# Ordering the vector engine's first message phase after the lane-row stores that read the shared one-hot buffer

A Trainium2 kernel in raw Bass, reviewed for correctness before it was run.

## The reference

~~~python
import numpy as np
import jax
import jax.numpy as jnp
def _softmax(x, axis=-1):
    return jax.nn.softmax(x, axis=axis)
def _gelu(x):
    return jax.nn.gelu(x, approximate=True)
def _silu(x):
    return jax.nn.silu(x)
def _sigmoid(x):
    return jax.nn.sigmoid(x)
def _layernorm(x, axis=-1, eps=1e-05):
    m = jnp.mean(x, axis=axis, keepdims=True)
    v = jnp.var(x, axis=axis, keepdims=True)
    return (x - m) / jnp.sqrt(v + eps)
def _scatter_add(tgt, idx, src, axis=0):
    return tgt.at[idx].add(src)
def _segment_sum(src, seg, n):
    return jax.ops.segment_sum(src, seg, n)
kernel_name = 'mk_gnn_resnorm_d4_gnn_r32_6e6a53'
def setup_inputs(seed: int=0):
    np.random.seed(seed)
    _w = jnp.asarray
    def _rec_inputs():
        import jax
        import jax.numpy as jnp
        _gk = jax.random.key(seed)
        x = -0.0009044 + 1 * jax.random.normal(jax.random.fold_in(_gk, 1), (3125, 16), jnp.float32)
        _s = jax.random.randint(jax.random.fold_in(_gk, 2), (50000,), 0, 3125, jnp.int32)
        _d = jax.random.randint(jax.random.fold_in(_gk, 3), (50000,), 0, 3125, jnp.int32)
        _loop = jnp.arange(3125, dtype=jnp.int32)
        src = jnp.concatenate([_s, _d, _loop])
        dst = jnp.concatenate([_d, _s, _loop])
        _o = jnp.argsort(dst, stable=True)
        src = src[_o]
        dst = dst[_o]
        edge_attr_16 = 0.000189758 + 1.00013 * jax.random.normal(jax.random.fold_in(_gk, 13), (103125, 16), jnp.float32)
        edge_attr_8 = -5.3897e-05 + 0.999841 * jax.random.normal(jax.random.fold_in(_gk, 14), (103125, 8), jnp.float32)
        edge_type_230 = jax.random.randint(jax.random.fold_in(_gk, 16), (103125,), 0, 230, jnp.int32)
        edge_type_8 = jax.random.randint(jax.random.fold_in(_gk, 17), (103125,), 0, 8, jnp.int32)
        node_vec1 = -0.00472126 + 0.997171 * jax.random.normal(jax.random.fold_in(_gk, 18), (3125, 1), jnp.float32)
        return (x, src, dst, edge_attr_16, edge_attr_8, edge_type_230, edge_type_8, node_vec1)
    x, src, dst, edge_attr_16, edge_attr_8, edge_type_230, edge_type_8, node_vec1 = _rec_inputs()
    def _L0_gnn_setup():
        import jax, jax.numpy as jnp
        import numpy as np
        N_NODES = 3125
        N_EDGES = 100000
        D_FEAT = 16
        key = jax.random.key(seed)
        k1, k2, k3 = jax.random.split(key, 3)
        x = jax.random.normal(k1, (N_NODES, D_FEAT), dtype=jnp.float32)
        edge_index = jax.random.randint(k2, (2, N_EDGES), 0, N_NODES, dtype=jnp.int64)
        edge_attr = jax.random.normal(k3, (N_EDGES, D_FEAT), dtype=jnp.float32)
        return {'x': x, 'edge_index': edge_index, 'edge_attr': edge_attr}
    _L0_gnn_all = _L0_gnn_setup()
    _L0_gnn_in = {k: v for k, v in _L0_gnn_all.items() if k in ()}
    del _L0_gnn_all
    def _L1_gnn_setup():
        import jax, jax.numpy as jnp
        import numpy as np
        N_NODES = 3125
        N_EDGES = 100000
        NUM_REL = 8
        def _rgcn_layer(x, src, dst, edge_type, W, root, bias):
            out = x @ root + bias
            x_src = x[src]
            for r in range(W.shape[0]):
                mask = (edge_type == r).astype(x.dtype)
                s = jax.ops.segment_sum(x_src * mask[:, None], dst, num_segments=x.shape[0])
                cnt = jax.ops.segment_sum(mask, dst, num_segments=x.shape[0])
                agg = s / jnp.clip(cnt, 1.0)[:, None]
                out = out + agg @ W[r]
            return out
        key = jax.random.key(seed)
        ks = jax.random.split(key, 9)
        x = jax.random.normal(ks[0], (N_NODES, 16), dtype=jnp.float32)
        edge_index = jax.random.randint(ks[1], (2, N_EDGES), 0, N_NODES, dtype=jnp.int32)
        edge_type = jax.random.randint(ks[2], (N_EDGES,), 0, NUM_REL, dtype=jnp.int32)
        s1 = 1.0 / np.sqrt(16.0)
        s2 = 1.0 / np.sqrt(32.0)
        W1 = jax.random.normal(ks[3], (NUM_REL, 16, 32), dtype=jnp.float32) * s1
        root1 = jax.random.normal(ks[4], (16, 32), dtype=jnp.float32) * s1
        b1 = jnp.zeros((32,), dtype=jnp.float32)
        W2 = jax.random.normal(ks[5], (NUM_REL, 32, 16), dtype=jnp.float32) * s2
        root2 = jax.random.normal(ks[6], (32, 16), dtype=jnp.float32) * s2
        b2 = jnp.zeros((16,), dtype=jnp.float32)
        return {'x': x, 'edge_index': edge_index, 'edge_type': edge_type, 'W1': W1, 'root1': root1, 'b1': b1, 'W2': W2, 'root2': root2, 'b2': b2}
    _L1_gnn_all = _L1_gnn_setup()
    _L1_gnn_in = {k: v for k, v in _L1_gnn_all.items() if k in ('W1', 'root1', 'b1', 'W2', 'root2', 'b2')}
    del _L1_gnn_all
    def _L2_gnn_setup():
        import jax, jax.numpy as jnp
        import numpy as np
        C = 0.01
        EPS = 1e-06
        MIN_NORM = 1e-10
        BALL_EPS = 1e-05
        def _norm(x):
            return jnp.sqrt(jnp.clip(jnp.sum(x * x, axis=-1, keepdims=True), MIN_NORM))
        def log_map_zero(x, c):
            sc = jnp.sqrt(c)
            n = _norm(x)
            return jnp.arctanh(jnp.clip(sc * n, -1.0 + BALL_EPS, 1.0 - BALL_EPS)) * x / (sc * n)
        def exp_map_zero(v, c):
            sc = jnp.sqrt(c)
            n = _norm(v)
            return jnp.tanh(sc * n) * v / (sc * n)
        def project_to_ball(x, c):
            n = _norm(x)
            maxn = (1.0 - BALL_EPS) / jnp.sqrt(c)
            return jnp.where(n > maxn, x * (maxn / n), x)
        def mobius_add(x, y, c):
            x2 = jnp.sum(x * x, axis=-1, keepdims=True)
            y2 = jnp.sum(y * y, axis=-1, keepdims=True)
            xy = jnp.sum(x * y, axis=-1, keepdims=True)
            num = (1.0 + 2.0 * c * xy + c * y2) * x + (1.0 - c * x2) * y
            den = 1.0 + 2.0 * c * xy + c * c * x2 * y2
            return num / jnp.clip(den, MIN_NORM)
        N, E, R, D = (50000, 12500, 230, 16)
        key = jax.random.key(seed)
        ks = jax.random.split(key, 8)
        h_hyper = project_to_ball(0.1 * jax.random.normal(ks[0], (N, D), dtype=jnp.float32), C)
        node_norm = jax.random.uniform(ks[1], (N, 1), dtype=jnp.float32)
        xav = float(np.sqrt(2.0 / (D + D)))
        rel_weight = xav * jax.random.normal(ks[2], (R, D, D), dtype=jnp.float32)
        loop_weight = xav * jax.random.normal(ks[3], (D, D), dtype=jnp.float32)
        rel_emb = 0.1 * jax.random.normal(ks[4], (R, D), dtype=jnp.float32)
        src = jax.random.randint(ks[5], (E,), 0, N, dtype=jnp.int32)
        dst = jax.random.randint(ks[6], (E,), 0, N, dtype=jnp.int32)
        etype = jax.random.randint(ks[7], (E,), 0, R, dtype=jnp.int32)
        return {'h_hyper': h_hyper, 'node_norm': node_norm, 'rel_weight': rel_weight, 'loop_weight': loop_weight, 'rel_emb': rel_emb, 'src': src, 'dst': dst, 'etype': etype}
    _L2_gnn_all = _L2_gnn_setup()
    _L2_gnn_in = {k: v for k, v in _L2_gnn_all.items() if k in ('rel_weight', 'loop_weight', 'rel_emb')}
    del _L2_gnn_all
    def _L3_gnn_setup():
        import jax, jax.numpy as jnp
        import numpy as np
        N_NODES = 3125
        N_EDGES = 100000
        D_NODE = 16
        D_EDGE = 8
        D_HIDDEN = 16
        key = jax.random.key(seed)
        ks = jax.random.split(key, 8)
        node_features = jax.random.normal(ks[0], (N_NODES, D_NODE), dtype=jnp.float32)
        edge_attr_e3nn = jax.random.normal(ks[1], (N_EDGES, D_EDGE), dtype=jnp.float32)
        node_attr_scalar_raw = jax.random.normal(ks[2], (N_NODES, 1), dtype=jnp.float32)
        W_msg_tp = jax.random.normal(ks[3], (D_NODE, D_EDGE, D_HIDDEN), dtype=jnp.float32)
        W_msg_lin = jax.random.normal(ks[4], (D_HIDDEN, D_HIDDEN), dtype=jnp.float32)
        W_upd_tp = jax.random.normal(ks[5], (D_NODE, D_HIDDEN, D_HIDDEN), dtype=jnp.float32)
        W_upd_lin = jax.random.normal(ks[6], (D_HIDDEN, D_NODE), dtype=jnp.float32)
        edge_index = jax.random.randint(ks[7], (2, N_EDGES), 0, N_NODES, dtype=jnp.int64)
        return {'node_features': node_features, 'edge_attr_e3nn': edge_attr_e3nn, 'node_attr_scalar_raw': node_attr_scalar_raw, 'W_msg_tp': W_msg_tp, 'W_msg_lin': W_msg_lin, 'W_upd_tp': W_upd_tp, 'W_upd_lin': W_upd_lin, 'edge_index': edge_index}
    _L3_gnn_all = _L3_gnn_setup()
    _L3_gnn_in = {k: v for k, v in _L3_gnn_all.items() if k in ('W_msg_tp', 'W_msg_lin', 'W_upd_tp', 'W_upd_lin')}
    del _L3_gnn_all
    return {'x': x, 'src': src, 'dst': dst, 'edge_attr_16': edge_attr_16, 'edge_attr_8': edge_attr_8, 'edge_type_230': edge_type_230, 'edge_type_8': edge_type_8, 'node_vec1': node_vec1, 'L1_gnn_W1': _L1_gnn_in['W1'], 'L1_gnn_root1': _L1_gnn_in['root1'], 'L1_gnn_b1': _L1_gnn_in['b1'], 'L1_gnn_W2': _L1_gnn_in['W2'], 'L1_gnn_root2': _L1_gnn_in['root2'], 'L1_gnn_b2': _L1_gnn_in['b2'], 'L2_gnn_rel_weight': _L2_gnn_in['rel_weight'], 'L2_gnn_loop_weight': _L2_gnn_in['loop_weight'], 'L2_gnn_rel_emb': _L2_gnn_in['rel_emb'], 'L3_gnn_W_msg_tp': _L3_gnn_in['W_msg_tp'], 'L3_gnn_W_msg_lin': _L3_gnn_in['W_msg_lin'], 'L3_gnn_W_upd_tp': _L3_gnn_in['W_upd_tp'], 'L3_gnn_W_upd_lin': _L3_gnn_in['W_upd_lin']}
def reference(x, src, dst, edge_attr_16, edge_attr_8, edge_type_230, edge_type_8, node_vec1, L1_gnn_W1, L1_gnn_root1, L1_gnn_b1, L1_gnn_W2, L1_gnn_root2, L1_gnn_b2, L2_gnn_rel_weight, L2_gnn_loop_weight, L2_gnn_rel_emb, L3_gnn_W_msg_tp, L3_gnn_W_msg_lin, L3_gnn_W_upd_tp, L3_gnn_W_upd_lin):
    import jax
    import jax.numpy as jnp
    def _L0_gnn_ref(x, edge_index, edge_attr):
        import jax, jax.numpy as jnp
        import numpy as np
        N_NODES = 3125
        N_EDGES = 100000
        D_FEAT = 16
        nb_node = x.shape[0]
        dst = edge_index[1]
        sums = jax.ops.segment_sum(edge_attr, dst, num_segments=nb_node)
        counts = jax.ops.segment_sum(jnp.ones((edge_attr.shape[0],), dtype=edge_attr.dtype), dst, num_segments=nb_node)
        denom = jnp.where(counts > 0, counts, jnp.ones_like(counts))
        return sums / denom[:, None]
    def _L1_gnn_ref(x, edge_index, edge_type, W1, root1, b1, W2, root2, b2):
        import jax, jax.numpy as jnp
        import numpy as np
        N_NODES = 3125
        N_EDGES = 100000
        NUM_REL = 8
        def _rgcn_layer(x, src, dst, edge_type, W, root, bias):
            out = x @ root + bias
            x_src = x[src]
            for r in range(W.shape[0]):
                mask = (edge_type == r).astype(x.dtype)
                s = jax.ops.segment_sum(x_src * mask[:, None], dst, num_segments=x.shape[0])
                cnt = jax.ops.segment_sum(mask, dst, num_segments=x.shape[0])
                agg = s / jnp.clip(cnt, 1.0)[:, None]
                out = out + agg @ W[r]
            return out
        src, dst = (edge_index[0], edge_index[1])
        h = _rgcn_layer(x, src, dst, edge_type, W1, root1, b1)
        h = jax.nn.relu(h)
        h = _rgcn_layer(h, src, dst, edge_type, W2, root2, b2)
        return h
    def _L2_gnn_ref(h_hyper, node_norm, rel_weight, loop_weight, rel_emb, src, dst, etype):
        import jax, jax.numpy as jnp
        import numpy as np
        C = 0.01
        EPS = 1e-06
        MIN_NORM = 1e-10
        BALL_EPS = 1e-05
        def _norm(x):
            return jnp.sqrt(jnp.clip(jnp.sum(x * x, axis=-1, keepdims=True), MIN_NORM))
        def log_map_zero(x, c):
            sc = jnp.sqrt(c)
            n = _norm(x)
            return jnp.arctanh(jnp.clip(sc * n, -1.0 + BALL_EPS, 1.0 - BALL_EPS)) * x / (sc * n)
        def exp_map_zero(v, c):
            sc = jnp.sqrt(c)
            n = _norm(v)
            return jnp.tanh(sc * n) * v / (sc * n)
        def project_to_ball(x, c):
            n = _norm(x)
            maxn = (1.0 - BALL_EPS) / jnp.sqrt(c)
            return jnp.where(n > maxn, x * (maxn / n), x)
        def mobius_add(x, y, c):
            x2 = jnp.sum(x * x, axis=-1, keepdims=True)
            y2 = jnp.sum(y * y, axis=-1, keepdims=True)
            xy = jnp.sum(x * y, axis=-1, keepdims=True)
            num = (1.0 + 2.0 * c * xy + c * y2) * x + (1.0 - c * x2) * y
            den = 1.0 + 2.0 * c * xy + c * c * x2 * y2
            return num / jnp.clip(den, MIN_NORM)
        c = C
        N = h_hyper.shape[0]
        h_tan = log_map_zero(h_hyper, c)
        msg_tan = jnp.einsum('ei,eio->eo', h_tan[src], rel_weight[etype])
        msg_tan = msg_tan + rel_emb[etype]
        msg = exp_map_zero(msg_tan, c)
        en = node_norm[dst, 0]
        norm_sum = jax.ops.segment_sum(en, dst, num_segments=N)
        w = en / (norm_sum[dst] + EPS)
        lam = 2.0 / (1.0 - c * jnp.sum(msg * msg, axis=-1) + EPS)
        wl = w * lam
        numer = jax.ops.segment_sum(wl[:, None] * msg, dst, num_segments=N)
        denom = jax.ops.segment_sum(wl, dst, num_segments=N) + EPS
        h_agg = project_to_ball(numer / denom[:, None], c)
        loop_hyp = exp_map_zero(h_tan @ loop_weight, c)
        h_new = mobius_add(h_agg, loop_hyp, c)
        return h_new
    def _L3_gnn_ref(node_features, edge_attr_e3nn, node_attr_scalar_raw, W_msg_tp, W_msg_lin, W_upd_tp, W_upd_lin, edge_index):
        import jax, jax.numpy as jnp
        import numpy as np
        N_NODES = 3125
        N_EDGES = 100000
        D_NODE = 16
        D_EDGE = 8
        D_HIDDEN = 16
        n_nodes = node_features.shape[0]
        row = edge_index[0]
        col = edge_index[1]
        norm_msg_tp = 1.0 / np.float32(np.sqrt(D_NODE * D_EDGE))
        norm_upd_tp = 1.0 / np.float32(np.sqrt(D_NODE * D_HIDDEN))
        norm_lin = 1.0 / np.float32(np.sqrt(D_HIDDEN))
        x_j = node_features[col]
        m = jnp.einsum('ei,ej,ijh->eh', x_j, edge_attr_e3nn, W_msg_tp) * norm_msg_tp
        m = jax.nn.silu(m)
        m = m @ W_msg_lin * norm_lin
        agg = jax.ops.segment_sum(m, row, num_segments=n_nodes)
        u = jnp.einsum('ni,nh,ihk->nk', node_features, agg, W_upd_tp) * norm_upd_tp
        u = jax.nn.silu(u)
        u = u @ W_upd_lin * norm_lin
        return node_features + u
    edge_index = jnp.stack([src, dst])
    deg = jnp.maximum(jax.ops.segment_sum(jnp.ones(dst.shape, jnp.float32), dst, num_segments=3125), 1.0)
    deg_isqrt = deg ** (-0.5)
    x = _layernorm(x + _L0_gnn_ref(x, edge_index, edge_attr_16), axis=-1)
    x = _layernorm(x + _L1_gnn_ref(x, edge_index, edge_type_8, L1_gnn_W1, L1_gnn_root1, L1_gnn_b1, L1_gnn_W2, L1_gnn_root2, L1_gnn_b2), axis=-1)
    x = _layernorm(x + _L2_gnn_ref(x, deg_isqrt[:, None], L2_gnn_rel_weight, L2_gnn_loop_weight, L2_gnn_rel_emb, src, dst, edge_type_230), axis=-1)
    x = _layernorm(x + _L3_gnn_ref(x, edge_attr_8, node_vec1, L3_gnn_W_msg_tp, L3_gnn_W_msg_lin, L3_gnn_W_upd_tp, L3_gnn_W_upd_lin, edge_index), axis=-1)
    return x
_drawn_inputs = setup_inputs
def setup_inputs(seed=0):
    import zlib
    import numpy as np
    out = dict(_drawn_inputs(seed))
    spreads = {'L1_gnn_b1': (0.0, 0.1), 'L1_gnn_b2': (0.0, 0.1)}
    factors = {'L2_gnn_rel_emb': 3.4}
    for name, (base, spread) in spreads.items():
        noise = np.random.default_rng([zlib.crc32(name.encode()), seed]).standard_normal(out[name].shape)
        drawn = base * np.exp(spread * noise) if base else spread * noise
        out[name] = jnp.asarray(drawn.astype(out[name].dtype))
    for name, factor in factors.items():
        out[name] = (out[name] * factor).astype(out[name].dtype)
    return out
~~~

## The kernel before

This version failed with a data race:

~~~text
RaceCondition: Single-core race (core 0)
WRITE(hot_lane) without proper synchronization with prior op READ(hot_lane) that updates lane_rows_stored to 16, but this WRITE only waited on lane_rows_stored >= 0. The prior op is SDMA packets on HWDGE queue of SP (qSPDynamicHW) engines 0,1,2,3,4,5,6,7,8,9,10,11,12,13,14,15 (#23 on engine 0).
Prior Instruction I-77 :  SP DMACopy wait:S[lane_rows_ready]>=1 out=[dt.bfloat16@lane_rows_l1a_set:[[806, 128], [1, 806]]] in=[dt.bfloat16@hot_lane_set+3224:[[6656, 128], [1, 806]]] queue=qSPDynamicHW mode=Copy oob_is_err=True cce_op=AluOpType.bypass single_packet=False ant_dge_precooked=True  update:S[lane_rows_stored]+=16
Current Instruction I-1312 : DVE TensorTensor out=[dt.float32@hot_lane_set:[[3328, 128], [1, 1664]]] in=[dt.float32@count_set:[[256, 128], [0, 13], [1, 128]], dt.float32@dst_key_set:[[806, 128], [1, 13], [0, 128]]] op=AluOpType.is_equal  update:S[messages_ready_l0]++1
~~~

Parts that the change does not touch are left out, as marked.

~~~python
from contextlib import ExitStack
import concourse.bass as bass
from concourse import mybir
F32 = mybir.dt.float32
BF16 = mybir.dt.bfloat16
I32 = mybir.dt.int32
ALU = mybir.AluOpType
ACT = mybir.ActivationFunctionType
AX_X = mybir.AxisListType.X
RMAX = bass.bass_isa.ReduceOp.max
P = 128
N_NODES = 3125
N_EDGES = 103125
NW = -(-N_NODES // P)
T = -(-N_EDGES // P)
G = 13
NG = T // G
assert T % G == 0 and NG % 2 == 0
ON_CHIP = {"l1a": 5, "l3": 2}
MAX_ON = max(ON_CHIP.values())
RUN = 3
RUNS = -(-G // RUN)
D = 16
# ... lines 24 to 27 left out
BANK = 512
WIDE = NW * R1 * D
BN = P // R1
NB = P * NW // BN
BW = P // BN
F = D + 1
BANK_B = BANK // F - 1
BANKS_B = -(-NB // BANK_B)
SUMS_B = BANKS_B * BANK_B
SHIFT = P - BN
MOVE = SUMS_B * F
TAB = R2 * D
CH = (TAB + D) // 8
LAST_TAB = TAB - 7 * CH
K1 = D + 1
KX = 3 * K1
KS = 2 * KX
C = 0.01
EPS = 1e-6
MIN_NORM = 1e-10
BALL_EPS = 1e-5
LN_EPS = 1e-5
MAXN = (1.0 - BALL_EPS) / 0.1
SMALL_ATANH = 0.2
SUB = [(0, 7), (7, G)]
def build(nc, x, dst, src, dst_flat, src_flat, tile_first, attr16, attr8, rel230, rel8, w1, root1, b1, w2, root2, b2,
          relw, loopw, relemb, wmsg, wmlin, wupd, wulin, out):
    x_table = nc.dram_tensor("x_table", [P * NW, D], F32, kind="Internal").ap()
    y_table = nc.dram_tensor("y_table", [P * NW * R1, D], F32, kind="Internal").ap()
    t_table = nc.dram_tensor("t_table", [P * NW * R2, D], F32, kind="Internal").ap()
    z_table = nc.dram_tensor("z_table", [P * NW, D], F32, kind="Internal").ap()
    lane_rows = {ph: nc.dram_tensor(f"lane_rows_{ph}", [P, T], BF16, kind="Internal").ap() for ph in ON_CHIP}
    ctx = ExitStack()
    with ctx:
        def sb(name, shape, dt=F32):
            return ctx.enter_context(nc.sbuf_tensor(name, shape, dt))
        def sem(name):
            return ctx.enter_context(nc.semaphore(name))
# ... lines 66 to 122 left out
        acc = ctx.enter_context(nc.psum_tensor("acc", [P, 7 * BANK], F32))
        misc = ctx.enter_context(nc.psum_tensor("misc", [P, BANK], F32))
# ... lines 125 to 186 left out
        PH = ("l0", "l1a", "l1b", "l2", "l3")
# ... lines 188 to 209 left out
        s_lanes = sem("lane_rows_ready")
        s_lstored = sem("lane_rows_stored")
        s_xpart = sem("feature_parts_ready")
        s_lrow = {ph: [sem(f"lane_row_loaded_{ph}_{s}") for s in range(2)] for ph in ON_CHIP}
# ... lines 214 to 242 left out
        COLUMNS = {"l0": F, "l1a": D, "l1b": D, "l2": F}
# ... lines 244 to 251 left out
        def _(sp):
# ... lines 253 to 270 left out
            for i, ph in enumerate(("l1a", "l3")):
                sp.dma_start(lane_rows[ph], flat_b[i]).then_inc(s_lstored, 16)
            sp.wait_ge(s_table, 1)
            sp.dma_start(x_table.rearrange("(p w) d -> p (w d)", p=P),
# ... lines 275 to 278 left out
            for q in range(3):
                sp.dma_start(w_low[q * K1:(q + 1) * K1, :], w_part[2]).then_inc(s_wstack, 16)
            sp.wait_ge(s_lstored, 32)
            def load_lanes(ph):
                n = ON_CHIP[ph]
# ... lines 284 to 403 left out
        def _(dve):
            V = nc.vector
# ... lines 406 to 437 left out
            SHR = ALU.arith_shift_right
# ... lines 439 to 455 left out
                if i == 0:
                    link(last)
            last.then_inc(s_lanes, 1)
            dve.wait_ge(s_lanes, 1)
            link(V.tensor_tensor(flt_t, dst_blk[:, :], flt_w, ALU.subtract))
            link(V.scalar_tensor_tensor(flt_u, flt_t, -1.0, flt_t, ALU.add, ALU.mult))
            V.reduce_max(flag[:, 0:1], flt_u, AX_X).then_inc(s_violation, 1)
            dve.wait_ge(s_allviol, 1)
            link(V.tensor_scalar(flag[:, 2:3], flag[:, 1:2], 0.0, None, ALU.is_equal))
            link(V.tensor_copy(flag_i[:, :], flag[:, 2:3]))
            link(V.tensor_scalar(flt_w, flt_w, flag[:, 2:3], None, ALU.mult))
            link(V.tensor_tensor(dst_blk[:, :], dst_blk[:, :], flt_w, ALU.subtract))
            link(V.tensor_scalar(flt_t, flt_w, float(BANK_B), None, ALU.is_ge))
            for b in range(2, BANKS_B):
                link(V.scalar_tensor_tensor(flt_t, flt_w, float(b * BANK_B), flt_t, ALU.is_ge, ALU.add))
            link(V.tensor_scalar(flt_t, flt_t, float(BANK - BANK_B * F), None, ALU.mult))
            link(V.scalar_tensor_tensor(flt_t, flt_w, float(F), flt_t, ALU.mult, ALU.add))
            link(V.tensor_copy(first_off[:, :, :], flt_t.rearrange("p (g k) -> p g k", k=G)[:, :, 0:G:RUN]))
            V.memset(tick[:, :], 0.0).then_inc(s_flag, 1)
            link(V.tensor_copy(part_i[:, 0:1], part[:, 0:1]))
            link(V.tensor_scalar(part_i[:, 1:2], part_i[:, 0:1], R1 - 1, None, ALU.bitwise_and))
            link(V.tensor_scalar(part_i[:, 2:3], part_i[:, 0:1], R1.bit_length() - 1, None, SHR))
            link(V.tensor_copy(part_f[:, 0:3], part_i[:, :]))
            link(V.tensor_scalar(part_f[:, 2:3], part_f[:, 2:3], float(SHIFT), None, ALU.add))
            link(V.tensor_scalar(part_f[:, 3:3 + R1], count[:, 0:R1], part_f[:, 1:2], None, ALU.is_equal))
            link(V.tensor_scalar(select[:, R1, :], count[:, 0:P + SHIFT], part_f[:, 2:3], None, ALU.is_equal))
            link(V.tensor_tensor(select[:, 0:R1, :], select[:, R1:R1 + 1, :].to_broadcast([P, R1, P + SHIFT]),
                                 part_f[:, 3:3 + R1][:, :, None].to_broadcast([P, R1, P + SHIFT]), ALU.mult))
            dve.wait_ge(s_flag, 1)
            narrow = dve.value_load(flag_i[0:1, 0:1], min_val=0, max_val=1)
            def hot_of(to, n, keys):
                return V.tensor_tensor(to, count[:, None, 0:n].to_broadcast([P, G, n]),
                                       keys[:, :, None].to_broadcast([P, G, n]), ALU.is_equal)
            NORM_STEPS = 11
            def norms(s, g, base):
                v = rows[:, s, :, :]
                n = [0]
                def step(ins):
                    n[0] += 1
                    ins.then_inc(s_step["l2"], 1)
                    dve.wait_ge(s_step["l2"], base + n[0])
                step(V.tensor_tensor(sq_e[:, :, :], v, v, ALU.mult))
                step(V.reduce_sum(col["ss"][:, :], sq_e[:, :, :], AX_X))
                V.tensor_scalar(col["ssc"][:, :], col["ss"][:, :], MIN_NORM, None, ALU.max).then_inc(s_norm, 1)
                dve.wait_ge(s_tanh, 2 * g + 2)
                step(V.reciprocal(col["rz"][:, :], col["z"][:, :]))
                step(V.tensor_tensor(col["u"][:, :], col["t"][:, :], col["rz"][:, :], ALU.mult))
                step(V.tensor_tensor(col["a"][:, :], col["u"][:, :], col["u"][:, :], ALU.mult))
                step(V.tensor_tensor(col["a"][:, :], col["a"][:, :], col["ss"][:, :], ALU.mult))
                step(V.tensor_scalar(col["q"][:, :], col["a"][:, :], -C, 1.0 + EPS, ALU.mult, ALU.add))
                step(V.reciprocal(col["q"][:, :], col["q"][:, :]))
                step(V.tensor_scalar(msg[:, s, :, D], col["q"][:, :], 2.0, None, ALU.mult))
                step(V.tensor_tensor(col["f"][:, :], msg[:, s, :, D], col["u"][:, :], ALU.mult))
                step(V.tensor_tensor(msg[:, s, :, 0:D], v, bc(col["f"], D), ALU.mult))
                assert n[0] == NORM_STEPS
            def lanes_hot(ph, g, s, i):
                n = ON_CHIP[ph]
                win = {"l1a": src_win, "l3": dst_win}[ph]
                dve.wait_ge(s_lrow[ph][s], 16 * (i + 1))
                if later(g):
                    dve.wait_ge(s_allw[ph], n * (g - 1))
                V.tensor_scalar(hot_T[s][:, 0:n * P], lane_row[s][:, 0:n * P], part[:, 0:1], None, ALU.is_equal
                                ).then_inc(s_hotT[ph], 1)
                if not_first(g):
                    dve.wait_ge(s_kept[ph], n * g)
                V.tensor_tensor(hot_window[:, 0:n, :], count[:, None, 0:NW].to_broadcast([P, n, NW]),
                                win[:, bass.ds(g * G + G - n, n)][:, :, None].to_broadcast([P, n, NW]), ALU.is_equal
                                ).then_inc(s_hotw[ph], 1)
            def keep(ph, g, s, k):
                n = ON_CHIP[ph]
                if k == 0:
                    dve.wait_ge(s_hotw[ph], g + 1)
                dve.wait_ge(s_allw[ph], n * g + k + 1)
                if not isinstance(g, int) or n * g + k >= 2:
                    dve.wait_ge(s_row[ph], n * g + k - 1)
                V.tensor_tensor(all_windows[(n * s + k) % 2].rearrange("p (w d) -> p w d", d=D),
                                misc[:, 0:NW * D].rearrange("p (w d) -> p w d", d=D),
                                hot_window[:, k, :][:, :, None].to_broadcast([P, NW, D]), ALU.mult
                                ).then_inc(s_kept[ph], 1)
            def own_row(ph, g, s, k):
                n = ON_CHIP[ph]
                dve.wait_ge(s_kept[ph], n * g + k + 1)
                V.reduce_sum(rows[:, s, G - n + k, :], all_windows[(n * s + k) % 2].rearrange("p (w d) -> p d w", d=D),
                             AX_X).then_inc(s_row[ph], 1)
            def own_rows(ph, g, s):
                n = ON_CHIP[ph]
                for k in range(n):
                    keep(ph, g, s, k)
                    if k:
                        own_row(ph, g, s, k - 1)
                own_row(ph, g, s, n - 1)
            def near_messages(ph):
                before = NORM_STEPS if ph == "l2" else 0
                on = ON_CHIP.get(ph, 0)
                def group(g, s, i):
                    if not_first(g):
                        dve.wait_ge(s_ready[ph], g)
                    if on and has_next(g):
                        keep(ph, g + 1, 1 - s, 0)
                    if later(g):
                        dve.wait_ge(s_used[ph], g - 1)
                    if ph == "l0":
                        val = attr16_sb[:, at(g), :]
                    else:
                        dve.wait_ge(s_landed[ph][s], 16 * (G - on) * (i + 1))
                        if on:
                            dve.wait_ge(s_row[ph], on * (g + 1))
                        val = rows[:, s, :, :]
                    if ph == "l2":
                        norms(s, g, (before + 1) * g)
                        val = msg[:, s, :, :]
                    mv = near(s)
                    f = val.shape[2]
                    blocks = hot_small[:, 0:G * 2].rearrange("p (k b) -> p k b", k=G)
                    hot_of(blocks, 2, dst_blk[:, at(g)]).then_inc(s_step[ph], 1)
                    dve.wait_ge(s_step[ph], (before + 1) * (g + 1))
                    V.tensor_tensor(mv[:, :, :, 0:f], blocks[:, :, :, None].to_broadcast([P, G, 2, f]),
                                    val[:, :, None, :].to_broadcast([P, G, 2, f]), ALU.mult)
                    if ph == "l0":
                        V.tensor_copy(mv[:, :, :, D], blocks)
                    hot_of(hot_lane[:, s, :, :], P, dst_key[:, at(g)]).then_inc(s_ready[ph], 1)
                    if on and has_next(g):
                        for k in range(1, on):
                            keep(ph, g + 1, 1 - s, k)
                            own_row(ph, g + 1, 1 - s, k - 1)
                        own_row(ph, g + 1, 1 - s, on - 1)
                        if has_next(g, 2):
                            lanes_hot(ph, g + 2, s, i + 1)
                if on:
                    lanes_hot(ph, 0, 0, 0)
                    own_rows(ph, 0, 0)
                    lanes_hot(ph, 1, 1, 0)
                pairs(dve, group, tail=2 if on else 0)
            def wide_messages(ph):
                before = NORM_STEPS if ph == "l2" else 0
                hot = hot_wide[:, :]
                on = ON_CHIP.get(ph, 0)
                def group(g, s, i):
                    if not_first(g):
                        dve.wait_ge(s_ready[ph], g)
                    if later(g):
                        dve.wait_ge(s_wused[ph], G * (g - 1))
                    if on:
                        own_rows(ph, g, s)
                        if has_next(g):
                            lanes_hot(ph, g + 1, 1 - s, i + s)
                        dve.wait_ge(s_row[ph], on * (g + 1))
                    if ph != "l0":
                        dve.wait_ge(s_landed[ph][s], 16 * (G - on) * (i + 1))
                    if ph == "l2":
                        norms(s, g, (before + G) * g)
                    hot_of(hot_lane[:, s, :, :], P, dst_key[:, at(g)])
                    for k in range(G):
                        tile = G * g + k
                        one = bass.ds(tile, 1)
                        val = {"l0": attr16_sb[:, one, :], "l2": msg[:, s, k:k + 1, :]}.get(ph, rows[:, s, k:k + 1, :])
                        f = val.shape[2]
                        if k:
                            dve.wait_ge(s_wready[ph], tile)
                        if not isinstance(g, int) or tile >= 2:
                            dve.wait_ge(s_wused[ph], tile - 1)
                        mv = wide((s * G + k) % 2)
                        V.tensor_tensor(hot, count[:, 0:NB], dst_blk[:, one].to_broadcast([P, NB]),
                                        ALU.is_equal).then_inc(s_step[ph], 1)
                        dve.wait_ge(s_step[ph], (before + G) * g + before + k + 1)
                        if ph == "l0":
                            V.tensor_copy(mv[:, :, D], hot)
                        V.tensor_tensor(mv[:, :, 0:f], hot[:, :, None].to_broadcast([P, NB, f]),
                                        val.to_broadcast([P, NB, f]), ALU.mult).then_inc(s_wready[ph], 1)
                    dve.wait_ge(s_wready[ph], G * (g + 1))
                    V.memset(tick[:, :], 0.0).then_inc(s_ready[ph], 1)
                if on:
                    lanes_hot(ph, 0, 0, 0)
                pairs(dve, group, tail=2 if on else 0)
            def messages(ph):
                with dve.If(narrow):
                    near_messages(ph)
                with dve.Else():
                    wide_messages(ph)
            def split_features():
                link(V.tensor_copy(nb[:, :, :], xc[:, :, :]))
                for i in range(3):
                    ins = V.tensor_copy(x_part[i], flat(nb[:, :, :]))
                    if i < 2:
                        link(ins)
                        link(V.tensor_tensor(flat(nb[:, :, :]), flat(nb[:, :, :]), x_part[i], ALU.subtract))
                ins.then_inc(s_xpart, 1)
            def to_tensor(ins):
                posed[0] += 1
                ins.then_inc(s_topose, 1)
                dve.wait_ge(s_posed, posed[0])
            posed = [0]
            def flat(ap):
                return ap.rearrange("p w d -> p (w d)")
            def sums_out(n):
                dve.wait_ge(s_summed, n)
                link(V.tensor_copy(sums_b.rearrange("p (k b) f -> p k (b f)", k=BANKS_B), acc_bank[:, :, 0:BANK_B * F]))
                firsts = sums_b.rearrange("p (k b) f -> p k b f", k=BANKS_B)[:, 1:, 0, :]
                return V.tensor_tensor(firsts, firsts, acc_bank[:, 0:BANKS_B - 1, BANK_B * F:(BANK_B + 1) * F], ALU.add)
            dve.wait_ge(s_attr16, 16)
            messages("l0")
            to_tensor(sums_out(1))
            link(V.tensor_scalar(inv_key[:, :], sums_b[:, 0:NB, D], 1.0, None, ALU.max))
            link(V.reciprocal(inv_key[:, :], inv_key[:, :]))
            link(V.tensor_copy(deg[:, :], node_sums[:, :, D]))
            to_act(V.tensor_scalar(s_["f"][:, :], deg[:, :], 1.0, None, ALU.max))
            link(V.reciprocal(s_["h"][:, :], s_["f"][:, :]))
            link(V.tensor_tensor(na[:, :, :], node_sums[:, :, 0:D], bc(s_["h"], D), ALU.mult))
            link(V.tensor_tensor(nb[:, :, :], na[:, :, :], xin[:, :, :], ALU.add))
            link(V.reciprocal(s_["g"][:, :], s_["g"][:, :]))
            link(V.tensor_tensor(s_["f"][:, :], s_["g"][:, :], deg[:, :], ALU.mult))
            link(V.tensor_scalar(s_["f"][:, :], s_["f"][:, :], EPS, None, ALU.add))
            link(V.reciprocal(s_["f"][:, :], s_["f"][:, :]))
            link(V.tensor_tensor(w_node[:, :], s_["g"][:, :], s_["f"][:, :], ALU.mult))
            layer_norm(nb[:, :, :])
            V.tensor_copy(x_one[:, :, 0:D], xc[:, :, :]).then_inc(s_table, 1)
            split_features()
            dve.wait_ge(s_weights, 14 * 16)
            for i in range(3):
                V.tensor_copy(w_part[i], w_rows).then_inc(s_wsplit, 1)
                if i < 2:
                    dve.wait_ge(s_wsplit, i + 1)
                    link(V.tensor_tensor(w_rows, w_rows, w_part[i], ALU.subtract))
            dve.wait_ge(s_lstored, 32)
            messages("l1a")
            V.scalar_tensor_tensor(gather_row[:, :], src_row[:, :], float(R1), rel_f[:, :], ALU.mult, ALU.add
                                   ).then_inc(s_index, 1)
            link(sums_out(2))
            to_tensor(V.tensor_tensor(means_b, sums_b[:, 0:NB, 0:D], inv_key[:, :, None].to_broadcast([P, NB, D]), ALU.mult))
            means = moving[:, 0, 0:WIDE].rearrange("p (w r d) -> p w r d", r=R1, d=D)
            for r in range(R1):
                last = V.tensor_copy(means[:, :, r, :], rel_ps(r).rearrange("p (w d) -> p w d", d=D))
            to_tensor(last)
            to_tensor(V.tensor_copy(moving[:, 1, 0:WIDE], acc[:, 0:NW * P]))
            to_tensor(V.tensor_copy(nodeT[0:D + 1, :, :].rearrange("p w e -> p (w e)"), acc[0:D + 1, 0:NW * P]))
            h_ps = acc[:, 0:NW * H1].rearrange("p (w f) -> p w f", f=H1)
            to_tensor(V.tensor_scalar(h_one[:, :, 0:H1], h_ps, 0.0, None, ALU.max))
            to_tensor(V.tensor_copy(nodeT[0:H1 + 1, :, :].rearrange("p w e -> p (w e)"), acc[0:H1 + 1, 0:NW * P]))
            V.tensor_copy(flat(base2[:, :, :]), misc[:, 0:NW * D])
            V.tensor_copy(moving[:, 0, 0:WIDE], acc[:, 0:WIDE]).then_inc(s_table, 1)
            dve.wait_ge(s_table, 2)
            V.memset(tick[:, :], 0.0).then_inc(s_sumread, 1)
            dve.wait_ge(s_written, 32)
            messages("l1b")
            V.scalar_tensor_tensor(gather_row[:, :], src_row[:, :], float(R2), rel230_f[:, :], ALU.mult, ALU.add
                                   ).then_inc(s_index, 1)
            link(sums_out(3))
            to_tensor(V.tensor_tensor(means_b, sums_b[:, 0:NB, 0:D], inv_key[:, :, None].to_broadcast([P, NB, D]), ALU.mult))
            link(V.tensor_tensor(flat(nb[:, :, :]), misc[:, 0:NW * D], flat(base2[:, :, :]), ALU.add))
            link(V.tensor_tensor(nb[:, :, :], nb[:, :, :], xc[:, :, :], ALU.add))
            layer_norm(nb[:, :, :])
            link(V.tensor_tensor(na[:, :, :], xc[:, :, :], xc[:, :, :], ALU.mult))
            link(V.reduce_sum(s_["a"][:, :], na[:, :, :], AX_X))
            to_act(V.tensor_scalar(s_["b"][:, :], s_["a"][:, :], MIN_NORM, None, ALU.max))
            link(V.tensor_scalar(s_["d"][:, :], s_["c"][:, :], 1.0 - BALL_EPS, -1.0 + BALL_EPS, ALU.min, ALU.max))
            link(V.tensor_scalar(s_["e"][:, :], s_["d"][:, :], 1.0, None, ALU.add))
            link(V.tensor_scalar(s_["a"][:, :], s_["d"][:, :], -1.0, 1.0, ALU.mult, ALU.add))
            link(V.reciprocal(s_["a"][:, :], s_["a"][:, :]))
            to_act(V.tensor_tensor(s_["f"][:, :], s_["e"][:, :], s_["a"][:, :], ALU.mult))
            link(V.reciprocal(s_["h"][:, :], s_["c"][:, :]))
            link(V.scalar_tensor_tensor(s_["e"][:, :], s_["g"][:, :], 0.5, s_["h"][:, :], ALU.mult, ALU.mult))
            link(V.tensor_tensor(s_["f"][:, :], s_["d"][:, :], s_["d"][:, :], ALU.mult))
            link(V.tensor_scalar(s_["a"][:, :], s_["f"][:, :], 1.0 / 13, 1.0 / 11, ALU.mult, ALU.add))
            for k in (9, 7, 5, 3, 1):
                link(V.tensor_tensor(s_["a"][:, :], s_["a"][:, :], s_["f"][:, :], ALU.mult))
                link(V.tensor_scalar(s_["a"][:, :], s_["a"][:, :], 1.0 / k, None, ALU.add))
            link(V.tensor_scalar(s_["b"][:, :], s_["c"][:, :], SMALL_ATANH, None, ALU.is_lt))
            link(V.tensor_tensor(s_["a"][:, :], s_["a"][:, :], s_["e"][:, :], ALU.subtract))
            link(V.tensor_tensor(s_["a"][:, :], s_["a"][:, :], s_["b"][:, :], ALU.mult))
            link(V.tensor_tensor(s_["e"][:, :], s_["e"][:, :], s_["a"][:, :], ALU.add))
            link(V.tensor_tensor(x_one[:, :, 0:D], xc[:, :, :], bc(s_["e"], D), ALU.mult))
            for i in range(3):
                link(V.tensor_copy(tan_part[:, i, :, :], x_one[:, :, :]))
                if i < 2:
                    link(V.tensor_tensor(x_one[:, :, :], x_one[:, :, :], tan_part[:, i, :, :], ALU.subtract))
            for q in range(6):
                last = V.tensor_copy(tan_stack[:, :, q * K1:(q + 1) * K1], tan_part[:, q % 3, :, :])
            to_tensor(last)
            V.tensor_copy(tan_stack_T.rearrange("p w e -> p (w e)"), acc[0:KS, 0:NW * P]).then_inc(s_tangent, 1)
            def evacuate(w, s, i):
                if later(w):
                    dve.wait_ge(s_tabst[s], 16 * i)
                for c in (1, 3, 5):
                    dve.wait_ge(s_tabps, 8 * w + c + 1)
                    V.tensor_copy(stage[s][:, c * CH:(c + 1) * CH], acc[:, c * BANK:c * BANK + CH]).then_inc(s_ev_v, 1)
                dve.wait_ge(s_tabps, 8 * w + 8)
                V.tensor_copy(loopv[:, bass.ds(w, 1), :].rearrange("p o d -> p (o d)"), misc[:, LAST_TAB:CH])
                V.tensor_copy(stage[s][:, 7 * CH:TAB], misc[:, 0:LAST_TAB]).then_inc(s_ev_v, 1)
            windows(dve, evacuate)
            dve.wait_ge(s_ev_v, 4 * NW)
            link(V.tensor_tensor(na[:, :, :], loopv[:, :, :], loopv[:, :, :], ALU.mult))
            link(V.reduce_sum(s_["a"][:, :], na[:, :, :], AX_X))
            to_act(V.tensor_scalar(s_["b"][:, :], s_["a"][:, :], MIN_NORM, None, ALU.max))
            to_act(V.memset(tick[:, :], 0.0))
            link(V.reciprocal(s_["c"][:, :], s_["c"][:, :]))
            link(V.tensor_tensor(s_["c"][:, :], s_["c"][:, :], s_["d"][:, :], ALU.mult))
            link(V.tensor_tensor(loopv[:, :, :], loopv[:, :, :], bc(s_["c"], D), ALU.mult))
            V.memset(tick[:, :], 0.0).then_inc(s_sumread, 1)
            messages("l2")
            V.tensor_copy(gather_row[:, :], dst_row[:, :]).then_inc(s_index, 1)
            to_tensor(sums_out(4))
            link(V.tensor_tensor(s_["a"][:, :], w_node[:, :], node_sums[:, :, D], ALU.mult))
            link(V.tensor_scalar(s_["a"][:, :], s_["a"][:, :], EPS, None, ALU.add))
            link(V.reciprocal(s_["a"][:, :], s_["a"][:, :]))
            link(V.tensor_tensor(s_["a"][:, :], s_["a"][:, :], w_node[:, :], ALU.mult))
            link(V.tensor_tensor(nb[:, :, :], node_sums[:, :, 0:D], bc(s_["a"], D), ALU.mult))
            link(V.tensor_tensor(na[:, :, :], nb[:, :, :], nb[:, :, :], ALU.mult))
            link(V.reduce_sum(s_["a"][:, :], na[:, :, :], AX_X))
            to_act(V.tensor_scalar(s_["b"][:, :], s_["a"][:, :], MIN_NORM, None, ALU.max))
            link(V.reciprocal(s_["d"][:, :], s_["c"][:, :]))
            link(V.tensor_scalar(s_["d"][:, :], s_["d"][:, :], MAXN, 1.0, ALU.mult, ALU.min))
            link(V.tensor_tensor(nb[:, :, :], nb[:, :, :], bc(s_["d"], D), ALU.mult))
            link(V.tensor_tensor(na[:, :, :], nb[:, :, :], nb[:, :, :], ALU.mult))
            link(V.reduce_sum(s_["a"][:, :], na[:, :, :], AX_X))
            link(V.tensor_tensor(na[:, :, :], loopv[:, :, :], loopv[:, :, :], ALU.mult))
            link(V.reduce_sum(s_["b"][:, :], na[:, :, :], AX_X))
            link(V.tensor_tensor(na[:, :, :], loopv[:, :, :], nb[:, :, :], ALU.mult))
            link(V.reduce_sum(s_["c"][:, :], na[:, :, :], AX_X))
            link(V.tensor_scalar(s_["c"][:, :], s_["c"][:, :], 2 * C, 1.0, ALU.mult, ALU.add))
            link(V.scalar_tensor_tensor(s_["e"][:, :], s_["b"][:, :], C, s_["c"][:, :], ALU.mult, ALU.add))
            link(V.tensor_tensor(s_["f"][:, :], s_["a"][:, :], s_["b"][:, :], ALU.mult))
            link(V.scalar_tensor_tensor(s_["f"][:, :], s_["f"][:, :], C * C, s_["c"][:, :], ALU.mult, ALU.add))
            link(V.tensor_scalar(s_["f"][:, :], s_["f"][:, :], MIN_NORM, None, ALU.max))
            link(V.reciprocal(s_["f"][:, :], s_["f"][:, :]))
            link(V.tensor_scalar(s_["a"][:, :], s_["a"][:, :], -C, 1.0, ALU.mult, ALU.add))
            link(V.tensor_tensor(nb[:, :, :], nb[:, :, :], bc(s_["e"], D), ALU.mult))
            link(V.tensor_tensor(na[:, :, :], loopv[:, :, :], bc(s_["a"], D), ALU.mult))
            link(V.tensor_tensor(nb[:, :, :], nb[:, :, :], na[:, :, :], ALU.add))
            link(V.tensor_tensor(nb[:, :, :], nb[:, :, :], bc(s_["f"], D), ALU.mult))
            link(V.tensor_tensor(nb[:, :, :], nb[:, :, :], xc[:, :, :], ALU.add))
            layer_norm(nb[:, :, :])
            V.memset(tick[:, :], 0.0).then_inc(s_table, 1)
            dve.wait_ge(s_table, 3)
            V.memset(tick[:, :], 0.0).then_inc(s_sumread, 1)
            split_features()
            dve.wait_ge(s_attr8, 16)
            hot_src = hot_small[:, :].rearrange("p (k w) -> p k w", k=G)
            def outer(g, s, i):
                dve.wait_ge(s_landed["l3"][s], 16 * (G - ON_CHIP["l3"]) * (i + 1))
                dve.wait_ge(s_row["l3"], ON_CHIP["l3"] * (g + 1))
                if later(g):
                    dve.wait_ge(s_trans, g - 1)
                V.tensor_tensor(outer_e[s].rearrange("p (k i j) -> p k i j", i=D, j=A8),
                                rows[:, s, :, :][:, :, :, None].to_broadcast([P, G, D, A8]),
                                attr8_sb[:, at(g), :][:, :, None, :].to_broadcast([P, G, D, A8]), ALU.mult
                                ).then_inc(s_outer, 1)
            def by_src(g, s, rows_of=None):
                if not_first(g):
                    dve.wait_ge(s_ready["l3"], 2 * g)
                if later(g):
                    dve.wait_ge(s_used["l3"], 2 * g - 2)
                hot_of(hot_src, NW, src_win[:, at(g)])
                hot_of(hot_lane[:, s, :, :], P, src_lane[:, at(g)]).then_inc(s_step["l3"], 1)
                dve.wait_ge(s_step["l3"], g + 1)
                dve.wait_ge(s_silu, g + 1)
                for q, (k0, k1) in enumerate(SUB):
                    if rows_of is not None:
                        keep("l3", rows_of, 1 - s, q)
                        if q:
                            own_row("l3", rows_of, 1 - s, q - 1)
                    if not_first(g):
                        dve.wait_ge(s_used["l3"], 2 * g - 1 + q)
                    n = k1 - k0
                    V.tensor_tensor(moving[:, q, 0:n * NW * D].rearrange("p (k w d) -> p k w d", w=NW, d=D),
                                    hot_src[:, k0:k1, :][:, :, :, None].to_broadcast([P, n, NW, D]),
                                    msg[:, s, k0:k1, 0:D][:, :, None, :].to_broadcast([P, n, NW, D]), ALU.mult
                                    ).then_inc(s_ready["l3"], 1)
                if rows_of is not None:
                    own_row("l3", rows_of, 1 - s, 1)
            def last_layer(g, s, i):
                outer(g, s, i)
                dve.wait_ge(s_outer, g + 1)
                if later(g):
                    by_src(g - 2, s, rows_of=g + 1 if has_next(g) else None)
                else:
                    own_rows("l3", g + 1, 1 - s)
                if has_next(g, 2):
                    lanes_hot("l3", g + 2, s, i + 1)
            assert ON_CHIP["l3"] == len(SUB)
            lanes_hot("l3", 0, 0, 0)
            own_rows("l3", 0, 0)
            lanes_hot("l3", 1, 1, 0)
            pairs(dve, last_layer, peel=4, tail=2)
            by_src(NG - 2, 0)
            by_src(NG - 1, 1)
            dve.wait_ge(s_summed, 5)
            lin = float(D ** -0.5)
            to_tensor(V.tensor_copy(flat(nb[:, :, :]), acc_src))
            to_tensor(V.tensor_copy(nodeT[0:D, :, :].rearrange("p w e -> p (w e)"), acc[0:D, 0:NW * P]))
            link(V.tensor_scalar(flat(na[:, :, :]), misc[:, 0:NW * D], lin, None, ALU.mult))
            pair_of = moving[:, :, :].rearrange("p s m -> p (s m)")[:, 0:NW * D * D]
            to_tensor(V.tensor_tensor(pair_of.rearrange("p (w i h) -> p w i h", i=D, h=D),
                                      xc[:, :, :, None].to_broadcast([P, NW, D, D]),
                                      na[:, :, None, :].to_broadcast([P, NW, D, D]), ALU.mult))
            to_tensor(V.tensor_copy(big[:, 0:NW * P], acc[:, 0:NW * P]))
            to_tensor(V.tensor_copy(big[:, NW * P:2 * NW * P], acc[:, 0:NW * P]))
            to_act(V.memset(tick[:, :], 0.0))
            to_tensor(V.memset(tick[:, :], 0.0))
            to_tensor(V.tensor_copy(nodeT[0:D, :, :].rearrange("p w e -> p (w e)"), acc[0:D, 0:NW * P]))
            link(V.tensor_scalar(flat(nb[:, :, :]), misc[:, 0:NW * D], lin, None, ALU.mult))
            link(V.scalar_tensor_tensor(nb[:, :, :], xc[:, :, :], 2.0, nb[:, :, :], ALU.mult, ALU.add))
            layer_norm(nb[:, :, :])
            V.memset(tick[:, :], 0.0).then_inc(s_out, 1)
        @block.tensor
        def _(pe):
            M = nc.tensor
            pe.wait_ge(s_topose, 1)
            pe.wait_ge(s_flag, 1)
            narrow = pe.value_load(flag_i[0:1, 0:1], min_val=0, max_val=1)
            turn = [1]
            loads = [0]
            def clear(banks):
                for b in range(banks):
                    M.matmul(acc[:, b * BANK:(b + 1) * BANK], zeros[:, 0:P], zeros[:, :], start=True, stop=True)
            def add(to, lanes, mv):
                return M.matmul(to, lanes, mv, start=False, stop=False, skip_group_check=True)
            def close():
                M.matmul(acc[:, 0:P], zeros[:, 0:P], zeros[:, 0:P], start=False, stop=True,
                         skip_group_check=True).then_inc(s_summed, 1)
            def on_chip(ph, g, s, k):
                n = ON_CHIP[ph]
                if k == 0:
                    pe.wait_ge(s_hotT[ph], g + 1)
                if not isinstance(g, int) or n * g + k >= 1:
# ... lines 880 to 1057 left out
def kernel(x, src, dst, edge_attr_16, edge_attr_8, edge_type_230, edge_type_8, node_vec1, L1_gnn_W1, L1_gnn_root1,
# ... lines 1059 to 1094 left out
    args = {k: nc.dram_tensor("in_" + k, a.shape, mybir.dt.from_np(a.dtype), kind="ExternalInput").ap()
            for k, a in arrays.items()}
    out = nc.dram_tensor("out", [P, NW * D], F32, kind="ExternalOutput").ap()
# ... lines 1098 to 1102 left out
~~~

## The change

During setup the bf16 lane numbers of all edges are staged inside `hot_lane`, and SP stores them to the two `lane_rows` DRAM tables that the `l1a` and `l3` on-chip row lookups read later. The message phases then reuse `hot_lane` for their destination one-hots. The change moves the vector engine's wait for both stores from just before `messages("l1a")` to just before `messages("l0")`, the first phase that overwrites the buffer. Nothing else in the data flow changes.

~~~diff
--- before.py
+++ after.py
@@ -652,8 +652,9 @@
                 link(V.tensor_copy(sums_b.rearrange("p (k b) f -> p k (b f)", k=BANKS_B), acc_bank[:, :, 0:BANK_B * F]))
                 firsts = sums_b.rearrange("p (k b) f -> p k b f", k=BANKS_B)[:, 1:, 0, :]
                 return V.tensor_tensor(firsts, firsts, acc_bank[:, 0:BANKS_B - 1, BANK_B * F:(BANK_B + 1) * F], ALU.add)
             dve.wait_ge(s_attr16, 16)
+            dve.wait_ge(s_lstored, 32)
             messages("l0")
             to_tensor(sums_out(1))
             link(V.tensor_scalar(inv_key[:, :], sums_b[:, 0:NB, D], 1.0, None, ALU.max))
             link(V.reciprocal(inv_key[:, :], inv_key[:, :]))
@@ -675,9 +676,8 @@
                 V.tensor_copy(w_part[i], w_rows).then_inc(s_wsplit, 1)
                 if i < 2:
                     dve.wait_ge(s_wsplit, i + 1)
                     link(V.tensor_tensor(w_rows, w_rows, w_part[i], ALU.subtract))
-            dve.wait_ge(s_lstored, 32)
             messages("l1a")
             V.scalar_tensor_tensor(gather_row[:, :], src_row[:, :], float(R1), rel_f[:, :], ALU.mult, ALU.add
                                    ).then_inc(s_index, 1)
             link(sums_out(2))
~~~

## The check

The check is the build for the chip, then a run in the instruction-level simulator with its race detector on. The run must end, and the outputs must be finite and agree with the reference within bounds. The ways it can end:

A. it passes
B. a data race: two accesses to the same memory (SBUF, PSUM or DRAM) that nothing orders, a PSUM bank conflict among them
C. a semaphore race: a wait that different increments can meet, or an increment or clear that is not ordered with a wait and can change what the wait sees
D. deadlock or hang: instructions wait on each other for ever, whether the build finds the cycle, the simulator stops, or the run times out
E. NaN or inf turns up in an output or on the way
F. wrong values: finite, but they differ from the reference by more than the check allows
G. a read of memory that was never written or still holds another tile's data, or an access out of bounds
H. the build refuses the kernel: no space, an operand or instruction that the hardware rules do not allow, or a check of the builder such as low-precision accumulation
I. the chip stops the program with an error

## The review, before the run

**The reported race.** I-77 reads `hot_lane` as bf16 from +3224, 806 columns per partition. If the offset is in bytes, and the second lane row follows directly, the two rows occupy bytes 3224 to 6448. Slot 0 of `hot_lane` is 13 × 128 fp32, which is 6656 bytes, so group 0 of `l0` overwrites at least part of what I-77 reads.
- The writer is `hot_of(hot_lane[:, s, :, :], P, dst_key[:, at(g)])`.
- The new `dve.wait_ge(s_lstored, 32)` stands before the `dve.If(narrow)` inside `messages("l0")`, so it covers both the narrow and the wide path.

**Count.** `s_lstored` is incremented by `sp.dma_start(lane_rows[ph], flat_b[i]).then_inc(s_lstored, 16)` for two phases, so its total is 32. Only the full total satisfies the wait. A partial mix of the two DMAs' increments cannot reach 32, so sharing the semaphore is safe. SP's own wait is also for 32, and no clear is visible.

**Deadlock.** The stores need `s_lanes >= 1`. DVE raises it well before `l0`, with `last.then_inc(s_lanes, 1)`. On SP the stores precede `sp.wait_ge(s_table, 1)`, which is the SP wait that needs `l0` to finish. In the failing run I-77 had already been issued when the `l0` write arrived, so nothing ahead of it on SP needs `l0`. The second store follows at once. No cycle is found.

**Removed wait.** The wait before `l1a` is dominated by the earlier one on the same engine. SP still waits for 32 before `load_lanes`, so the DRAM read after write stays ordered.

**Other DVE writes during the stores.** The `flt_t`, `flt_u`, `select` and `part_f` writes come between `s_lanes` and `l0`. They precede I-1312 in DVE order, and the detector did not object to them.

**On-chip path, not reached by the failing run.**
- `hot_T[s]`: rewriting for group g waits `s_allw >= n*(g-1)`, which is exactly all products through group g-2.
- `lane_row`: `lanes_hot(ph, g + 2, s, i + 1)` matches `16 * (i + 1)` per slot. The wide form's `i + s` gives 0, 1, 1 for groups 1, 2, 3, which is right.
- `hot_window`: rewriting waits `s_kept >= n*g`. In `near_messages` all keeps of g+1 precede `lanes_hot(g+2)`.
- `all_windows`: index `(n*s+k)%2` equals the parity of `n*g+k` for n=5 and n=2. The wait `s_row >= n*g+k-1` covers the read two steps back.
- `misc`: `keep` waits `s_allw >= n*g+k+1`. The PE side begins its guard for `n*g+k >= 1`, but its body is not shown.
- `rows`: `own_row` for g+1 writes slot 1-s, last read by group g-1. That read is closed by `s_ready >= g` in `l1a` and by `s_outer >= g+1` in `l3`.
- `l3` start: `own_rows("l3", g + 1, 1 - s)` at g=1 needs `s_hotw >= 3`, and `lanes_hot` for group 2 runs at the end of g=0.
- `hot_lane` between phases: each `sums_out` waits `s_summed` before the next phase rewrites it.

**Numerics.** Lane numbers 0 to 127 are exact in bf16. `split_features` uses three bf16 parts, which nearly restores fp32. `l1a` selects by `src_win` and `l3` by `dst_win`, as the reference does. Rows whose window does not match become zero, so the lookup adds no NaN.

**Build.** The change only moves a wait instruction, and the earlier version already built and ran.

**Least trust.** The unshown PE order of `on_chip` against accumulation in `l1a` and `l3`, SP's `load_lanes` reuse guards, and the aliasing of `x_part`, `lane_row` and `all_windows`. The failing run stopped in the first `l0` group, so it exercised none of them. The visible half of each protocol closes.

A 0.69, B 0.13, C 0.02, D 0.05, E 0.01, F 0.06, G 0.02, H 0.01, I 0.01

Forecast: A.

## The result

The version passed the check.

## Why

The failing report fixes what had to be ordered.
- **Prior read:** I-77 is the SP store into `lane_rows_l1a`. It reads bf16 data out of `hot_lane` and updates `lane_rows_stored`.
- **Current write:** I-1312 is a DVE `is_equal` that writes 1664 fp32 from the start of `hot_lane`, which is slot 0 (13 × 128). It had "only waited on lane_rows_stored >= 0".
- **Path:** I-1312 also updates `messages_ready_l0`. Only the narrow form puts an increment on that instruction (`hot_of(hot_lane[:, s, :, :], P, dst_key[:, at(g)]).then_inc(s_ready[ph], 1)`), so the narrow path was the one running.

**The race.** The new `dve.wait_ge(s_lstored, 32)` comes before `messages("l0")` in DVE program order, and therefore before its `dve.If(narrow)`. Every later write to `hot_lane` by the vector engine, in either slot and either branch, comes after both stores. The exact byte range of the staged rows therefore no longer matters. Placed only inside `near_messages`, the wait would have left the wide branch's `hot_of` unordered (not run).

**The count.** `sp.dma_start(lane_rows[ph], flat_b[i]).then_inc(s_lstored, 16)` runs for two phases, giving 16 + 16 = 32. Waiting for the full total leaves no partial mix of the two DMAs that could pass. A wait for 16 could have been met while the second store, or part of the first, was still reading (not run).

**No deadlock.** In DVE order, `last.then_inc(s_lanes, 1)` precedes the new wait. In SP order, the stores precede `sp.wait_ge(s_table, 1)`, and DVE first raises `s_table` after `l0`, at `V.tensor_copy(x_one[:, :, 0:D], xc[:, :, :]).then_inc(s_table, 1)`. I-77 itself waits only for `lane_rows_ready` >= 1, which DVE has already raised. Had the stores stood after the `s_table` wait, DVE would have waited for SP and SP for DVE (not run).

**The removed wait.** The one before `messages("l1a")` waited on the same semaphore for the same value, on the same engine, later in the program. The earlier wait implies it. SP keeps its own `sp.wait_ge(s_lstored, 32)` before `load_lanes`, so the DRAM tables are read back only after both writes.

**The later phases.** The failing run stopped in the first `l0` group. The pass is the only run evidence for what follows it. The visible guards agree with it:
- `hot_T[s]` is rewritten for group g only after `s_allw[ph]` reaches `n * (g - 1)`, which is every product through group g-2.
- `all_windows[(n * s + k) % 2]` is rewritten only after `s_row[ph]` reaches `n * g + k - 1`, which closes the read two steps back.

**What this does not settle.**
- The passing run shows no detected race on the path it executed and outputs within the check's bounds, not which of the program's many guards is needed.
- If the passing run used inputs like the failing one, it took the narrow branch, so the wide branch rests on reading alone.
- The PE and SP halves of the lookup protocols are known only through the pass.

## On a chip

The new order rests on the full DMA increment count, which the Trainium skill's "DMA: Bandwidth & Descriptors" says does mean that all data has landed, so it should carry over to a chip. Accuracy stays open: "ScalarE: Activation LUTs" describes table fits with error budgets as loose as 65536 ULP for sqrt, and nothing shown tells how closely the simulator reproduces them. The wide branch is open on both.

## The review in hindsight

The forecast was right. The deciding step was to place the wait "before the `dve.If(narrow)` inside `messages("l0")`", with the total of 32, and then to check SP's order: the stores precede the `s_table` wait that needs `l0` to finish. That closed both the old race and the deadlock which an earlier wait could have introduced.

It also saw that the failing run had ended in the first `l0` group, and so went through the `l1a` and `l3` buffers instead of taking them as proven. The arithmetic quoted there holds, for example `i + s` giving 0, 1, 1 for groups 1, 2, 3.

One thing was available and not used. The increment on I-1312 identifies the narrow path, which would have shown that the failing run gave the wide path no support, and that on like inputs the checked run would not execute it either. The layout in bytes was rightly left conditional, since the argument does not need it.

## What to carry to other kernels

When a buffer is used first as staging for a DMA store and then as scratch, order the first rewrite after the store's full count, as here by a wait on the writing engine before it, and not only the consumer of the stored table, whose reads still need their own ordering after the store. After moving a wait earlier, check on the issuing engine that the awaited DMA does not itself stand behind something the waiter raises later. A race report ends the run, so read the phases after it as untested, and use the increment printed on the reported instruction, where the branches differ in it, to tell which branch had been running.
